# A change to a kernel

A Trainium2 kernel in raw Bass. Each change is traced through the code before it is run; then its result is given, and at the end why.

## The inputs

From the reference program:

~~~python
kernel_name = 'mk_macaron_d2_jaxref_r8_14e3b7'
~~~

The reference program's inputs, by name, type and shape:

~~~text
L0_attn_hidden_states: float32 [4, 512, 128]
L0_attn_attention_mask: float32 [4, 128]
L0_attn_rel_embeddings: float32 [64, 128]
L0_attn_Wq: float32 [128, 128]
L0_attn_bq: float32 [128]
L0_attn_Wk: float32 [128, 128]
L0_attn_bk: float32 [128]
L0_attn_Wv: float32 [128, 128]
L0_attn_bv: float32 [128]
L0_attn_Wo: float32 [128, 128]
L0_attn_bo: float32 [128]
L0_attn_ln_scale: float32 [128]
L0_attn_ln_bias: float32 [128]
L0_ffn_switch_w: float32 [128, 8]
L0_ffn_switch_b: float32 [8]
L0_ffn_w1: float32 [8, 128, 512]
L0_ffn_b1: float32 [8, 512]
L0_ffn_w2: float32 [8, 512, 128]
L0_ffn_b2: float32 [8, 128]
L1_attn_Wk: float32 [128, 128]
L1_attn_bk: float32 [128]
L1_attn_Wq: float32 [128, 128]
L1_attn_bq: float32 [128]
L1_attn_Wv: float32 [128, 128]
L1_attn_bv: float32 [128]
L1_attn_Wp: float32 [128, 128]
L1_attn_bp: float32 [128]
L1_ffn_signatures_raw: float32 [64, 128]
L1_ffn_knot_values: float32 [8]
L1_ffn_temperature: float32 [1]
L1_ffn_compress_w1: float32 [128, 32]
L1_ffn_compress_b1: float32 [32]
L1_ffn_compress_w2: float32 [32, 2]
L1_ffn_compress_b2: float32 [2]
L1_ffn_spline_w1: float32 [64, 2, 16]
L1_ffn_spline_b1: float32 [64, 16]
L1_ffn_spline_w2: float32 [64, 16, 1]
L1_ffn_spline_b2: float32 [64, 1]
L1_ffn_directions: float32 [64, 128]
L1_ffn_norm_gamma: float32 [128]
L1_ffn_norm_beta: float32 [128]
L1_ffn_output_scale: float32 [1]
~~~

## The kernel

This version passes the check below. Parts that the changes do not touch are left out, as marked.

~~~python
# ... lines 1 to 4 stand in the diff
F32 = mybir.dt.float32
BF16 = mybir.dt.bfloat16
I32 = mybir.dt.int32
ALU = mybir.AluOpType
ACT = mybir.ActivationFunctionType
AX = mybir.AxisListType
P = 128
B, S, D = 4, 512, 128
# ... lines 13 to 16 left out
SLOTS = -(-(TILES + EXPERTS - 1) // UNROLL) * UNROLL
# ... lines 18 to 34 left out
HEADS, DH = 16, 8
BUCKETS, MAX_REL = 32, 64
NB = S // 64
WIN = 192
GROUP = 4
GROUPS = HEADS // GROUP
T4 = S // P
# ... lines 42 to 63 left out
RUNS, LEFT, RIGHT, LEFT_ROWS, RIGHT_ROWS = bucket_runs()
USED = sorted({r for run in RUNS for r in run[2:]} | set(LEFT_ROWS) | set(RIGHT_ROWS))
CUT = next(n for n in range(1, len(USED)) if USED[n] != USED[n - 1] + 1)
STRETCHES = [(USED[0], 0, CUT), (USED[CUT], CUT, len(USED) - CUT)]
NP_ = len(USED)
ROW_OF = {p: n for n, p in enumerate(USED)}
HUGE = 3.0e38
TABLE_ROWS = HEADS * NP_
FAR_PITCH = 1280
FAR_LEN = 384
MARGIN = 384
NARROW = 128
LEFT_ROW, RIGHT_ROW = ROW_OF[LEFT_ROWS[0]], ROW_OF[RIGHT_ROWS[0]]
assert LEFT_ROWS[0] == LEFT_ROWS[1] and RIGHT_ROWS[0] == RIGHT_ROWS[1]
TABLE_CHUNKS = 5
CHUNK = TABLE_ROWS // TABLE_CHUNKS
assert CHUNK * TABLE_CHUNKS == TABLE_ROWS and CHUNK % HEADS == 0 and CHUNK <= P
BATCH_CHUNKS = 2 * (TABLE_CHUNKS + 1)
EXT = TABLE_ROWS + P
# ... lines 83 to 89 stand in the diff
        lo, hi = reach.get(pk, (WIN, 0))
        reach[pk] = (min(lo, 64 - d1), max(hi, 128 - d0))
# ... lines 92 to 96 left out
        starts.append(next(c for c in (0, 64, 32) if hi == 0 or (lo >= c and hi <= c + NARROW)))
    groups = []
    for n, c in enumerate(starts):
        if groups and groups[-1][2] == c:
            groups[-1][1] = n + 1
        else:
# ... lines 103 to 108 stand in the diff
    six = np.arange(6)[:, None]
    hot_low, hot_high = (own == six).astype(np.float32), (own == six + 2).astype(np.float32)
    none = np.zeros((6, S), np.float32)
# ... lines 112 to 119 left out
def attention_dram(nc):
    def dram(n, shape, dt=F32):
        return nc.dram_tensor(n, shape, dt).ap()
    return {
        "stack": [dram(f"stacked_{n}", (MARGIN + B * HEADS * 32 * FAR_PITCH,)) for n in "qk"],
        "tab": [dram(f"position_{n}", (B, MARGIN + TABLE_ROWS * S + MARGIN)) for n in "qk"],
        "near": dram("near_terms", (B, P, 64, WIN)),
    }
def clear_semaphores(nc, sems):
    numbers = sorted(s.num for s in sems)
    starts = [n for n in numbers if n - 1 not in numbers]
    ends = [n + 1 for n in numbers if n + 1 not in numbers]
    with nc.Block() as block:
        @block.sync
        def _(sp):
            for first, end in zip(starts, ends):
                sp.sem_clear(range(first, end))
def constants_phase(nc, ctx, x, x_dram, xs_dram):
    def sb(n, shape, dt=F32):
        return ctx.enter_context(nc.sbuf_tensor(f"c_{n}", shape, dt))
    c = {
        "ident": sb("ident", [P, P]),
# ... lines 142 to 153 left out
    filled = ctx.enter_context(nc.semaphore("filled"))
# ... lines 155 to 157 left out
    with nc.sbuf_tensor("c_zeros", [P, SLOTS, D], F32) as zeros, nc.Block() as block:
# ... lines 159 to 197 left out
        last = dve.bn_stats(stats[:, t, :], x[:, t, :])
    done(last)
    for t in range(TILES):
        last = dve.bn_aggr(mv[:, t, :], stats[:, t, :])
# ... lines 202 to 212 left out
        last = engine.tensor_scalar(scaled[:, t, :], y[:, t, :], mv[:, t, 0:1], newton[:, 4, t:t + 1],
                                    ALU.subtract, ALU.mult)
# ... lines 215 to 217 left out
def chain_on(engine, sem):
    count = [0]
    def done(instruction):
        count[0] += 1
# ... lines 222 to 228 stand in the diff
        own_sems = []
        def sb(n, shape, dt=F32):
            return ctx.enter_context(nc.sbuf_tensor(f"{name}_{n}", shape, dt))
        def ps(n, shape, dt=F32):
            return ctx.enter_context(nc.psum_tensor(f"{name}_{n}", shape, dt))
        def sem(n):
            own_sems.append(ctx.enter_context(nc.semaphore(f"{name}_{n}")))
            return own_sems[-1]
        def soft_dma_sem(n):
            return kept.enter_context(nc.semaphore(f"{name}_{n}"))
# ... lines 239 to 243 left out
        xn = sb("xn", [P, TILES, D])
# ... lines 245 to 257 left out
        first = sb("first", [P, TILES])
        onehot = sb("onehot", [P, TILES, EXPERTS])
        onehot_b = sb("onehot_b", [P, TILES, EXPERTS], BF16)
        over = sb("over", [P, EXPERTS, TILES])
        n_slots = sb("n_slots", [P, EXPERTS])
        before = sb("before", [P, EXPERTS, EXPERTS])
# ... lines 264 to 267 left out
        pos = sb("pos", [P, TILES])
# ... lines 269 to 284 left out
        switch_in, weights_in = sem("switch_in"), sem("weights_in")
        chain = sem("chain")
        var_ready, std_ready = sem("var_ready"), sem("std_ready")
        xn_ready, xnT_psum, xnT_ready = sem("xn_ready"), sem("xnT_psum"), sem("xnT_ready")
# ... lines 289 to 322 left out
        with nc.Block() as block:
            @block.sync
            def _(sp):
                sp.dma_start(switch_w[:, :], w["switch_w"]).then_inc(switch_in, 16)
                sp.dma_start(switch_b[:, :], w["switch_b"].unsqueeze(0).partition_broadcast(P)).then_inc(switch_in, 16)
# ... lines 328 to 332 left out
                for dst, src in loads:
                    sp.dma_start(dst, src).then_inc(weights_in, 16)
# ... lines 335 to 340 stand in the diff
                sp.wait_ge(scattered, 16 * TILES)
                def load_tokens(i, j):
# ... lines 343 to 354 left out
            def _(pool):
# ... lines 356 to 370 left out
                for t in range(TILES):
                    pool.indirect_dma_start(
                        yg[:, t, :], None, ys_dram[:, :],
                        bass.IndirectOffsetOnAxis(ap=pos_i[:, t:t + 1], axis=0)).then_inc(gathered[t // 4], 16)
            @block.scalar
            def _(act):
                act.wait_ge(var_ready, 1)
                nc.scalar.activation(newton[:, 0, :], mv[:, :, 1], ACT.Sqrt, bias=c["eps5"][:, 0:1]).then_inc(std_ready, 1)
                for g in range(4):
                    act.wait_ge(xnT_psum, g + 1)
# ... lines 381 to 386 stand in the diff
                        last = nc.scalar.activation(h[:, j, k, :], psU[:, j % 2, k, :], ACT.Gelu_apprx_tanh,
                                                    bias=mine[:, j, SLAB_B1 + k:SLAB_B1 + k + 1])
# ... lines 389 to 401 left out
            def _(dve):
# ... lines 403 to 435 left out
                dve.tensor_copy(pos_i[:, :], pos[:, :]).then_inc(pos_ready, 1)
# ... lines 437 to 439 left out
                dve.tensor_scalar(owner_i[:, :], owner[:, :], float(EXPERTS - 1), None, ALU.min).then_inc(owner_ready, 1)
                dve.wait_ge(b1_psum, 1)
# ... lines 442 to 447 stand in the diff
                def to_ys(i, j):
# ... lines 449 to 466 left out
            def _(pe):
# ... lines 468 to 488 left out
                for t in range(TILES):
                    n = TILES - t
                    last = pe.matmul(ps_rank[:, t + 1:TILES + 1, :], c["ones_b"][:, :],
                                     onehot_b[:, t:t + 1, :].broadcast_to((P, n, EXPERTS)),
                                     start=False, stop=(t == TILES - 1), skip_group_check=True)
# ... lines 494 to 499 stand in the diff
                    pe.transpose(psT[:, j % 2, 0, :], xs[:, j, :], c["ident"][:, :]).then_inc(xsT_psum[j], 1)
# ... lines 501 to 515 left out
                def body(i, steps):
                    for j in steps:
                        if at := behind(i, j, DOWN_LAG):
                            down(*at)
                        if at := behind(i, j, UP_LAG):
                            up(*at)
                        if at := behind(i, j, 0):
# ... lines 523 to 532 stand in the diff
            return ctx.enter_context(nc.sbuf_tensor(f"{name}_{n}", shape, dt))
        def ps(n, shape, dt=F32):
            return ctx.enter_context(nc.psum_tensor(f"{name}_{n}", shape, dt))
        def sem(n):
            own_sems.append(ctx.enter_context(nc.semaphore(f"{name}_{n}")))
            return own_sems[-1]
        GROUPS_ALL = B * GROUPS
# ... lines 540 to 554 stand in the diff
        rows = sb("rows", [P, ROW_BUFS, S])
        v = sb("v", [P, TILES, HEADS, DH + 1])
        rows_q, rows_k = sb("rows_q", [P, NP_ * 64]), sb("rows_k", [P, NP_ * NARROW])
        near = sb("near", [P, 64 * WIN])
        qs, ks = sb("qs", [P, 2, S]), sb("ks", [P, 2, S])
        bias = sb("bias", [P, GROUP, BIAS_COLS])
        prob, neg_top = sb("prob", [P, SLOTS_, S]), sb("neg_top", [P, SLOTS_])
# ... lines 562 to 584 stand in the diff
            sem("scores_psum"), sem("neg_ready"), sem("prob_ready"), sem("turned_psum"))
# ... lines 586 to 592 stand in the diff
            order = [*range(TABLE_CHUNKS), *range(TABLE_CHUNKS + 1, 2 * TABLE_CHUNKS + 1), TABLE_CHUNKS, 2 * TABLE_CHUNKS + 1]
            return order[k]
        def chunk_side(m):
            return m // (TABLE_CHUNKS + 1), m % (TABLE_CHUNKS + 1)
        def late_quad(cn):
            return cn - EARLY + 1
        def view(what, offset, *dims):
            t = what[:, :].tensor
            return bass.AP(t, offset, [(t.shape[1], P), *dims])
        def near_part(engine, q0, q1, between):
            for a in range(q0, q1, 16):
                for rows_, c0, c1 in ((LEFT_ROW, 0, a + 16 + 64 - LEFT), (RIGHT_ROW, a + 64 - RIGHT, WIN)):
                    last = engine.tensor_tensor(
                        view(near, a * WIN + c0, (WIN, 16), (1, c1 - c0)), view(rows_q, rows_ * 64 + a, (1, 16), (0, c1 - c0)),
                        view(rows_k, rows_ * NARROW + c0 - NARROW_AT[rows_], (0, 16), (1, c1 - c0)), ALU.add)
            between(last)
            for d0, d1, pq, pk in RUNS:
                at, width = q0 + 64 - d1, d1 - d0 + 1
                last = engine.tensor_tensor(
                    view(near, q0 * WIN + at, (WIN + 1, q1 - q0), (1, width)),
                    view(rows_q, ROW_OF[pq] * 64 + q0, (1, q1 - q0), (0, width)),
                    view(rows_k, ROW_OF[pk] * NARROW + at - NARROW_AT[ROW_OF[pk]], (1, q1 - q0), (1, width)), ALU.add)
            return last
# ... lines 616 to 637 stand in the diff
                    sp.wait_ge(rows_ready, cn + 1)
                    if k < TABLE_CHUNKS:
                        dst = bass.AP(dram["tab"][side].tensor, b * span + MARGIN + k * CHUNK * S, [(S, CHUNK), (1, S)])
                    else:
                        dst = bass.AP(dram["stack"][side].tensor, MARGIN + b * HEADS * 32 * FAR_PITCH,
                                      [(32 * FAR_PITCH, HEADS), (FAR_PITCH, DH), (1, S)])
                    sp.dma_start(dst, rows[0:chunk_rows(m), cn % ROW_BUFS, :]).then_inc(rows_out[cn % ROW_BUFS], 16)
# ... lines 645 to 669 stand in the diff
                        sp.dma_start(dst[:, n % 2, :], src).then_inc(tiles_in[n % 2], 16)
                def load_bias(n, t):
                    for s in range(2):
                        src = bass.AP(dram["near"].tensor, n * GROUP * (NB * 64 * WIN) + (2 * t + s) * (64 * WIN),
# ... lines 674 to 702 stand in the diff
                        if n >= 2:
                            sp.wait_ge(scores_psum, 16 * (n - 1))
                        if g == 0:
# ... lines 706 to 745 stand in the diff
                    act.wait_ge(var_ready, n)
                    nc.scalar.activation(newton[:, 0, a:e], mv[:, a:e, 1], ACT.Sqrt, bias=c["eps5"][:, 0:1]).then_inc(std_ready, 1)
                def copy_xT(g):
                    act.wait_ge(xT_psum, g + 1)
                    nc.scalar.copy(xnT[:, 4 * g:4 * g + 4, :], ps_t[:, g % 2, :, :]).then_inc(xT_ready, 1)
                def copy_rows(cn, bank):
                    m = chunk_of(cn % BATCH_CHUNKS)
                    n = chunk_rows(m)
                    act.wait_ge(tab_psum, cn + 1)
                    if cn >= ROW_BUFS:
                        act.wait_ge(rows_out[cn % ROW_BUFS], 16 * (cn // ROW_BUFS))
                    nc.scalar.activation(rows[0:n, cn % ROW_BUFS, :], bank[0:n, :], ACT.Identity,
# ... lines 758 to 772 stand in the diff
                for cn in range(2 * TABLE_CHUNKS, EARLY):
                    copy_rows(cn, ps_s[:, cn % 4, :])
                def copy_turned(u):
                    act.wait_ge(turned_psum, u + 1)
                    nc.scalar.copy(probT[:, u // GROUP % 2, u % GROUP, :, :], ps_t[:, u % 2, :, :]).then_inc(copied_act, 1)
# ... lines 778 to 803 left out
            def _(dve):
# ... lines 805 to 812 left out
                def normalise(n, a, e):
# ... lines 814 to 819 left out
                    for t in range(a, e):
                        dve.tensor_scalar(xn[:, t, :], x[:, t, :], mv[:, t, 0:1], newton[:, 4, t:t + 1],
# ... lines 822 to 845 stand in the diff
                                      (ps_c, ps_g)[b % 2][:, :].rearrange("p (t h d) -> p t h d", t=T4, h=HEADS),
# ... lines 847 to 856 stand in the diff
                def add_terms(u):
                    n, t, j = u // 16, u // GROUP % T4, u % GROUP
# ... lines 859 to 868 left out
                def close_heads(q):
# ... lines 870 to 872 left out
                    dve.reciprocal(rate[:, :], by_head[:, :, DH]).then_inc(rates_ready, 1)
                    dve.wait_ge(rates_ready, q + 1)
                    dve.tensor_tensor(heads_out[:, t, n, :].rearrange("p (j d) -> p j d", j=GROUP), by_head[:, :, 0:DH],
                                      rate[:, :].unsqueeze(2).broadcast_to((P, GROUP, DH)), ALU.mult).then_inc(heads_ready, 1)
                for q in range(QUADS + 4):
# ... lines 878 to 883 left out
                    if 3 <= q < QUADS + 3:
# ... lines 885 to 905 stand in the diff
                        pe.wait_ge(xn_ready, t + 1)
# ... lines 907 to 910 left out
                def row_products(cn, bank):
                    b, m = cn // BATCH_CHUNKS, chunk_of(cn % BATCH_CHUNKS)
                    side, k = chunk_side(m)
                    n = chunk_rows(m)
                    pe.matmul(bank[0:n, :], wext[:, side, k * CHUNK:k * CHUNK + n],
# ... lines 916 to 922 stand in the diff
                    row_products(cn, ps_s[:, cn % 4, :])
                for cn in range(2 * TABLE_CHUNKS):
# ... lines 925 to 978 left out
                for q in range(QUADS + 3):
# ... lines 980 to 995 left out
                    if EARLY <= cn < B * BATCH_CHUNKS:
                        if cn == EARLY + 1:
                            pe.wait_ge(rows_ready, cn)
# ... lines 999 to 1005 stand in the diff
        own_sems = []
        def sb(n, shape, dt=F32):
            return ctx.enter_context(nc.sbuf_tensor(f"{name}_{n}", shape, dt))
        def ps(n, shape, dt=F32):
            return ctx.enter_context(nc.psum_tensor(f"{name}_{n}", shape, dt))
        def sem(n):
            own_sems.append(ctx.enter_context(nc.semaphore(f"{name}_{n}")))
            return own_sems[-1]
# ... lines 1014 to 1021 left out
        weights_in, chain = sem("weights_in"), sem("chain")
# ... lines 1023 to 1026 left out
        with nc.Block() as block:
# ... lines 1028 to 1068 left out
            def _(dve):
                done = chain_on(dve, chain)
                dve.wait_ge(weights_in, 64)
# ... lines 1072 to 1077 left out
                normalise_tokens(dve, done, y, (stats, mv, rstd, newton), 1e-7, std_ready, var_ready)
                dve.sem_inc(norm_ready, 1)
# ... lines 1080 to 1090 stand in the diff
    with ExitStack() as ctx:
        own_sems = []
        def sb(n, shape, dt=F32):
            return ctx.enter_context(nc.sbuf_tensor(f"{name}_{n}", shape, dt))
        def ps(n, shape, dt=F32):
            return ctx.enter_context(nc.psum_tensor(f"{name}_{n}", shape, dt))
        def sem(n):
            own_sems.append(ctx.enter_context(nc.semaphore(f"{name}_{n}")))
            return own_sems[-1]
# ... lines 1100 to 1115 left out
        xn = sb("xn", [P, TILES, D])
# ... lines 1117 to 1121 left out
        at = sb("at", [P, TILES * 8])
# ... lines 1123 to 1129 left out
        best, marks, first = sb("best", [P, TILES]), sb("marks", [P, TILES, 8]), sb("first", [P, TILES])
# ... lines 1131 to 1149 left out
        weights_in, sigs_ready, sigsT_psum = sem("weights_in"), sem("sigs_ready"), sem("sigsT_psum")
        score_w_ready = sem("score_w_ready")
        chain = sem("chain")
        var_ready, std_ready = sem("var_ready"), sem("std_ready")
        xn_ready, xnT_psum, xnT_ready = sem("xn_ready"), sem("xnT_psum"), sem("xnT_ready")
# ... lines 1155 to 1358 left out
                        last = pe.transpose(psT[0:SIGS, g % 2, k, :], tile_hot[:, 4 * g + k, :], c["ident"][:, :])
# ... lines 1360 to 1375 left out
def causal_phase(nc, name, x, consts, w):
    c = consts
    scale = float(D) ** -0.5
    with ExitStack() as ctx:
        own_sems = []
        def sb(n, shape, dt=F32):
            return ctx.enter_context(nc.sbuf_tensor(f"{name}_{n}", shape, dt))
        def ps(n, shape, dt=F32):
            return ctx.enter_context(nc.psum_tensor(f"{name}_{n}", shape, dt))
        def sem(n):
            own_sems.append(ctx.enter_context(nc.semaphore(f"{name}_{n}")))
            return own_sems[-1]
        T = S // P
# ... lines 1389 to 1391 left out
        xn = sb("xn", [P, TILES, D])
# ... lines 1393 to 1403 left out
        over = sb("over", [P, 2, S])
# ... lines 1405 to 1411 left out
        weights_in, chain = sem("weights_in"), sem("chain")
        var_ready, std_ready = sem("var_ready"), sem("std_ready")
        xn_ready, xT_psum, xT_ready = sem("xn_ready"), sem("xT_psum"), sem("xT_ready")
# ... lines 1415 to 1572 left out
        clear_semaphores(nc, own_sems)
def network(nc, inputs, out, tables):
    def weights(prefix, *more):
        names = {n[len(prefix):]: a for n, a in inputs.items() if n.startswith(prefix)}
        return {**names, **{n: tables[n] for n in more}}
    sorted_tokens = nc.dram_tensor("sorted_tokens", (SLOTS * P, D), F32).ap()
    sorted_results = nc.dram_tensor("sorted_results", (SLOTS * P, D), F32).ap()
# ... lines 1580 to 1587 stand in the diff
        spline_phase(nc, "l1f1", x, c, weights("L1_ffn_"))
        x_out = ctx.enter_context(nc.semaphore("x_out"))
# ... lines 1590 to 1609 left out
~~~

## The check

Each version is built for the chip and then run in the instruction-level simulator with its race detector on. The run must end, and the outputs must be finite and agree with the reference within bounds. A version can fail by a data race, a semaphore race, a deadlock, NaN or inf, wrong values, a read of memory that it has not written, or a refusal by the build. The simulator fills memory that was never written with NaN and refuses most reads of bytes that still belong to an earlier tile.

## Change 1, to the kernel above

~~~diff
--- before.py
+++ after.py
@@ -1,4 +1,4 @@
-from contextlib import ExitStack
+from contextlib import ExitStack, contextmanager
 import numpy as np
 import concourse.bass as bass
 from concourse import mybir
@@ -83,7 +83,8 @@
 NEAR_AT = {0: 0, 3: 576, 1: 896, 2: 1344}
 BIAS_COLS = 1664
 FIRST_KEY = {t: NEAR_AT[t] - (2 * t - 1) * 64 for t in range(T4)}
-DVE_ROWS = 48
+NEAR_PIECES = ((0, 32), (32, 64))
+TAB_SPAN = 2 * MARGIN + TABLE_ROWS * S
 def narrow_starts():
     reach = {}
     for d0, d1, _, pk in RUNS:
@@ -103,6 +104,10 @@
             groups.append([n, n + 1, c])
     return starts, groups
 NARROW_AT, NARROW_GROUPS = narrow_starts()
+ROWS_CHUNK = CHUNK // HEADS
+NARROW_PIECES = [[(max(n0, k * ROWS_CHUNK), min(n1, (k + 1) * ROWS_CHUNK), c) for n0, n1, c in NARROW_GROUPS
+                  if n0 < (k + 1) * ROWS_CHUNK and n1 > k * ROWS_CHUNK] for k in range(TABLE_CHUNKS)]
+ROW_LOADS = TABLE_CHUNKS + sum(len(p) for p in NARROW_PIECES)
 def host_tables():
     p = np.arange(P)
     own = np.arange(S) // 64
@@ -222,7 +227,7 @@
         instruction.then_inc(sem, 1)
         engine.wait_ge(sem, count[0])
     return done
-def ffn_phase(nc, kept, name, x, consts, w, scratch_dram):
+def ffn_phase(nc, kept, name, x, consts, w, scratch_dram, aside=None):
     c = consts
     xs_dram, ys_dram = scratch_dram
     with ExitStack() as ctx:
@@ -335,6 +340,8 @@
                 for e in range(EXPERTS):
                     sp.dma_start(experts[:, e, SLAB_W2:SLAB_B2].rearrange("p (k d) -> p k d", k=FC),
                                  w["w2"][e].rearrange("(k p) d -> p k d", p=P)).then_inc(weights_in, 16)
+                if aside:
+                    aside.load(sp)
                 sp.wait_ge(weights_in, FFN_LOADS * 16)
                 sp.wait_ge(b1_ready, 1)
                 sp.wait_ge(owner_ready, 1)
@@ -381,6 +388,8 @@
                     nc.scalar.copy(xnT[:, 4 * g:4 * g + 4, :], psT[:, g % 2, :, :]).then_inc(xnT_ready, 1)
                 act.wait_ge(shifted_ready, 1)
                 nc.scalar.activation(exps[:, :, :], shifted[:, :, :], ACT.Exp).then_inc(exps_ready, 1)
+                if aside:
+                    aside.copy(act)
                 def activate(i, j):
                     act.wait_ge(up_ready[j], i + 1)
                     for k in range(FC):
@@ -442,6 +451,8 @@
                 dve.tensor_copy(experts[:, :, SLAB_B1:SLAB], psU[:, 0, 0, 0:EXPERTS * FC].rearrange("p (e k) -> p e k", e=EXPERTS))\
                     .then_inc(b1_ready, 1)
                 done(dve.tensor_scalar(half_gate[:, :], gate[:, :], 0.5, None, ALU.mult))
+                if aside:
+                    aside.shape(dve)
                 def to_xsT(i, j):
                     dve.wait_ge(xsT_psum[j], i + 1)
                     dve.tensor_copy(xsT[:, j, :], psT[:, j % 2, 0, :]).then_inc(xsT_ready[j], 1)
@@ -494,6 +505,8 @@
                 last.then_inc(rank_ready, 1)
                 pe.wait_ge(weights_in, FFN_LOADS * 16)
                 pe.transpose(psU[:, 0, 0, 0:EXPERTS * FC], b1[:, :], c["ident"][0:EXPERTS * FC, 0:EXPERTS * FC]).then_inc(b1_psum, 1)
+                if aside:
+                    aside.multiply(pe)
                 pe.wait_ge(b1_ready, 1)
                 def turn(i, j):
                     pe.wait_ge(xs_in[j], i * 16 + 16)
@@ -523,10 +536,106 @@
                             turn(*at)
                 rounds(pe, body, DOWN_LAG)
         clear_semaphores(nc, own_sems)
-def relative_attend(nc, name, x, xn, heads_out, consts, w, dram):
+class AttentionWeights:
+    LOADS = 8
+    BLOCK_STORES = 2 * B + 4
+    def __init__(self, nc, ctx, name, consts, w, dram):
+        self.nc, self.name, self.w, self.dram, self.ident = nc, name, w, dram, consts["ident"]
+        self.own_sems = []
+        def sb(n, shape):
+            return ctx.enter_context(nc.sbuf_tensor(f"{name}_{n}", shape, F32))
+        def sem(n):
+            self.own_sems.append(ctx.enter_context(nc.semaphore(f"{name}_{n}")))
+            return self.own_sems[-1]
+        self.wext, self.row_bias = sb("wext", [P, 2, EXT]), sb("row_bias", [P, BATCH_CHUNKS])
+        self.wv, self.bv = sb("wv", [P, D]), sb("bv", [P, D])
+        self.loaded, self.blocks_out, self.chain = sem("loaded"), sem("blocks_out"), sem("chain")
+        self.w_turned, self.w_ready, self.pos_psum, self.pext_ready = (
+            sem("w_turned"), sem("w_ready"), sem("pos_psum"), sem("pext_ready"))
+        self.wext_psum, self.wext_copied, self.bias_psum, self.wext_ready = (
+            sem("wext_psum"), sem("wext_copied"), sem("bias_psum"), sem("wext_ready"))
+    @contextmanager
+    def scratch(self):
+        with ExitStack() as ctx:
+            def sb(n, shape):
+                return ctx.enter_context(self.nc.sbuf_tensor(f"{self.name}_{n}", shape, F32))
+            self.wq, self.wk, self.rel = sb("wq", [P, D]), sb("wk", [P, D]), sb("rel", [2 * BUCKETS, D])
+            self.bq, self.bk, self.own_head = sb("bq", [P, 1]), sb("bk", [P, 1]), sb("own_head", [P, HEADS])
+            self.turned_w, self.pos = sb("turned_w", [P, 2 * D + 2 * BUCKETS]), sb("pos", [P, 2 * BUCKETS])
+            self.pext = sb("pext", [P, 2, EXT])
+            self.ps = ctx.enter_context(self.nc.psum_tensor(f"{self.name}_ps", [P, 2, S], F32))
+            yield
+    def load(self, sp):
+        w = self.w
+        for dst, src in ((self.wq, w["Wq"]), (self.wk, w["Wk"]), (self.rel, w["rel_embeddings"]), (self.own_head, w["own_head"]),
+                         (self.bq, w["bq"].unsqueeze(1)), (self.bk, w["bk"].unsqueeze(1)), (self.wv, w["Wv"]),
+                         (self.bv, w["bv"].unsqueeze(0).partition_broadcast(P))):
+            sp.dma_start(dst[:, :], src).then_inc(self.loaded, 16)
+        plain = w["block_rows"].tensor
+        for b in range(B):
+            for side in range(2):
+                dst = bass.AP(self.dram["stack"][side].tensor, MARGIN + (b * HEADS * 32 + 8) * FAR_PITCH,
+                              [(32 * FAR_PITCH, HEADS), (FAR_PITCH, 24), (1, S)])
+                src = bass.AP(plain, side * 24 * S, [(0, HEADS), (S, 24), (1, S)])
+                sp.dma_start(dst, src).then_inc(self.blocks_out, 16)
+        for side in range(2):
+            for edge in (0, MARGIN + TABLE_ROWS * S):
+                sp.dma_start(bass.AP(self.dram["tab"][side].tensor, edge, [(TAB_SPAN, B), (1, MARGIN)]),
+                             bass.AP(plain, 0, [(0, B), (1, MARGIN)])).then_inc(self.blocks_out, 16)
+    def multiply(self, pe):
+        ident = self.ident
+        pe.wait_ge(self.loaded, 16 * self.LOADS)
+        pe.transpose(self.ps[:, 0, 0:D], self.wq[:, :], ident[:, :])
+        pe.transpose(self.ps[:, 0, D:2 * D], self.wk[:, :], ident[:, :])
+        pe.transpose(self.ps[:, 0, 2 * D:2 * D + 2 * BUCKETS], self.rel[:, :], ident[0:2 * BUCKETS, 0:2 * BUCKETS])\
+            .then_inc(self.w_turned, 1)
+        pe.wait_ge(self.w_ready, 1)
+        pe.matmul(self.ps[:, 1, 0:2 * BUCKETS], self.wk[:, :], self.turned_w[:, 2 * D:], start=True, stop=True)\
+            .then_inc(self.pos_psum, 1)
+        pe.wait_ge(self.pext_ready, 1)
+        for side in range(2):
+            lhsT = self.turned_w[:, side * D:side * D + D]
+            if side:
+                pe.wait_ge(self.wext_copied, 1)
+            pe.matmul(self.ps[:, 0, :], lhsT, self.pext[:, side, 0:S], start=True, stop=True).then_inc(self.wext_psum, 1)
+            if side:
+                pe.wait_ge(self.wext_ready, 1)
+            pe.matmul(self.ps[:, 1, 0:EXT - S], lhsT, self.pext[:, side, S:], start=True, stop=True).then_inc(self.wext_psum, 1)
+        pe.wait_ge(self.wext_copied, 2)
+        for m in range(BATCH_CHUNKS):
+            side, k = divmod(m, TABLE_CHUNKS + 1)
+            last = pe.matmul(self.ps[:, 0, m:m + 1], self.pext[:, side, k * CHUNK:k * CHUNK + P], (self.bq, self.bk)[side][:, 0:1],
+                             start=True, stop=True)
+        last.then_inc(self.bias_psum, 1)
+    def shape(self, dve):
+        done = chain_on(dve, self.chain)
+        inv = 1.0 / float(np.sqrt(np.float32(DH * 3)))
+        pos, pext = self.pos, self.pext
+        dve.wait_ge(self.w_turned, 1)
+        dve.tensor_copy(self.turned_w[:, :], self.ps[:, 0, 0:2 * D + 2 * BUCKETS]).then_inc(self.w_ready, 1)
+        dve.wait_ge(self.pos_psum, 1)
+        done(dve.tensor_scalar(pos[:, :], self.ps[:, 1, 0:2 * BUCKETS], self.bk[:, 0:1], inv, ALU.add, ALU.mult))
+        for p0, n0, n in STRETCHES:
+            wide = (P, n, HEADS)
+            last = dve.tensor_tensor(pext[:, 0, n0 * HEADS:(n0 + n) * HEADS].rearrange("p (r h) -> p r h", h=HEADS),
+                                     pos[:, p0:p0 + n].unsqueeze(2).broadcast_to(wide),
+                                     self.own_head[:, :].unsqueeze(1).broadcast_to(wide), ALU.mult)
+        done(last)
+        dve.tensor_copy(pext[:, 1, 0:TABLE_ROWS], pext[:, 0, 0:TABLE_ROWS])
+        dve.tensor_scalar(pext[:, 0, TABLE_ROWS:], self.ident[:, :], inv, None, ALU.mult)
+        dve.tensor_copy(pext[:, 1, TABLE_ROWS:], self.ident[:, :]).then_inc(self.pext_ready, 1)
+    def copy(self, act):
+        for side in range(2):
+            act.wait_ge(self.wext_psum, 2 * side + 1)
+            self.nc.scalar.copy(self.wext[:, side, 0:S], self.ps[:, 0, :]).then_inc(self.wext_copied, 1)
+            act.wait_ge(self.wext_psum, 2 * side + 2)
+            self.nc.scalar.copy(self.wext[:, side, S:], self.ps[:, 1, 0:EXT - S]).then_inc(self.wext_ready, 1)
+        act.wait_ge(self.bias_psum, 1)
+        self.nc.scalar.copy(self.row_bias[:, :], self.ps[:, 0, 0:BATCH_CHUNKS]).then_inc(self.wext_ready, 1)
+def relative_attend(nc, kept, name, x, xn, heads_out, consts, aside, dram):
     c = consts
-    inv = 1.0 / float(np.sqrt(np.float32(DH * 3)))
     ident = c["ident"]
+    wext, row_bias, wv, bv = aside.wext, aside.row_bias, aside.wv, aside.bv
     with ExitStack() as ctx:
         own_sems = []
         def sb(n, shape, dt=F32):
@@ -540,15 +649,7 @@
         QUADS = GROUPS_ALL * T4
         SLOTS_ = 6
         ROW_BUFS = 4
-        EARLY = 2 * BATCH_CHUNKS
-        wq, wk, wv = sb("wq", [P, D]), sb("wk", [P, D]), sb("wv", [P, D])
-        bq, bk, bv = sb("bq", [P, 1]), sb("bk", [P, 1]), sb("bv", [P, D])
-        rel = sb("rel", [2 * BUCKETS, D])
-        own_head = sb("own_head", [P, HEADS])
-        turned_w = sb("turned_w", [P, 2 * D + 2 * BUCKETS])
-        pos = sb("pos", [P, 2 * BUCKETS])
-        wext = sb("wext", [P, 2, EXT])
-        row_bias = sb("row_bias", [P, BATCH_CHUNKS])
+        EARLY = 3 * BATCH_CHUNKS
         stats, mv = sb("stats", [P, TILES, 6]), sb("mv", [P, TILES, 2])
         rstd, newton = sb("rstd", [P, TILES]), sb("newton", [P, 5, TILES])
         xnT = sb("xnT", [P, TILES, P])
@@ -562,23 +663,19 @@
         probT = sb("probT", [P, 2, GROUP, T4, P])
         headT = sb("headT", [P, P])
         rate = sb("rate", [P, GROUP])
-        pext = probT[:, 0, :, :, :].rearrange("p j i q -> p (j i q)")[:, 0:2 * EXT].rearrange("p (s n) -> p s n", s=2)
         ps_s = ps("ps_s", [P, GROUP, S])
         ps_t = ps("ps_t", [P, 2, T4, P])
         ps_c = ps("ps_c", [P, S])
         ps_g = ps("ps_g", [P, S])
-        weights_in, blocks_out = sem("weights_in"), sem("blocks_out")
-        filled, chain, v_ones = sem("filled"), sem("chain"), sem("v_ones")
-        w_turned, w_ready, pos_psum, pext_ready = sem("w_turned"), sem("w_ready"), sem("pos_psum"), sem("pext_ready")
-        wext_psum, wext_ready, bias_psum = sem("wext_psum"), sem("wext_ready"), sem("bias_psum")
+        filled, chain = sem("filled"), sem("chain")
         var_ready, std_ready = sem("var_ready"), sem("std_ready")
         xn_ready, xT_psum, xT_ready = sem("xn_ready"), sem("xT_psum"), sem("xT_ready")
         v_psum, v_ready = sem("v_psum"), sem("v_ready")
         tab_psum, rows_ready = sem("tab_psum"), sem("rows_ready")
         rows_out = [sem(f"rows_out{k}") for k in range(ROW_BUFS)]
-        rows_in, far_out, near_out = sem("rows_in"), sem("far_out"), sem("near_out")
+        rows_in, far_out = sem("rows_in"), sem("far_out")
+        near_out = kept.enter_context(nc.semaphore(f"{name}_near_out"))
         near_steps, near_dve, near_pool = sem("near_steps"), sem("near_dve"), sem("near_pool")
-        near_chain = sem("near_chain")
         tiles_in = [sem(f"tiles_in{k}") for k in range(2)]
         bias_in = [sem(f"bias_in{t}") for t in range(T4)]
         scores_psum, neg_ready, prob_ready, turned_psum = (
@@ -586,7 +683,6 @@
         copied_act, copied_dve = sem("copied_act"), sem("copied_dve")
         weighed, headT_ready, heads_turned, rates_ready, heads_ready = (
             sem("weighed"), sem("headT_ready"), sem("heads_turned"), sem("rates_ready"), sem("heads_ready"))
-        LOADS = 8
         def chunk_rows(m):
             return CHUNK if m % (TABLE_CHUNKS + 1) < TABLE_CHUNKS else P
         def chunk_of(k):
@@ -616,22 +712,7 @@
         with nc.Block() as block:
             @block.sync
             def _(sp):
-                for dst, src in ((wq[:, :], w["Wq"]), (wk[:, :], w["Wk"]), (rel[:, :], w["rel_embeddings"]),
-                                 (own_head[:, :], w["own_head"]), (bq[:, :], w["bq"].unsqueeze(1)), (bk[:, :], w["bk"].unsqueeze(1)),
-                                 (wv[:, :], w["Wv"]), (bv[:, :], w["bv"].unsqueeze(0).partition_broadcast(P))):
-                    sp.dma_start(dst, src).then_inc(weights_in, 16)
-                plain = w["block_rows"].tensor
-                for b in range(B):
-                    for side in range(2):
-                        dst = bass.AP(dram["stack"][side].tensor, MARGIN + (b * HEADS * 32 + 8) * FAR_PITCH,
-                                      [(32 * FAR_PITCH, HEADS), (FAR_PITCH, 24), (1, S)])
-                        src = bass.AP(plain, side * 24 * S, [(0, HEADS), (S, 24), (1, S)])
-                        sp.dma_start(dst, src).then_inc(blocks_out, 16)
-                span = 2 * MARGIN + TABLE_ROWS * S
-                for side in range(2):
-                    for edge in (0, MARGIN + TABLE_ROWS * S):
-                        sp.dma_start(bass.AP(dram["tab"][side].tensor, edge, [(span, B), (1, MARGIN)]),
-                                     bass.AP(plain, 0, [(0, B), (1, MARGIN)])).then_inc(blocks_out, 16)
+                span = TAB_SPAN
                 def store_chunk(cn):
                     b, m = cn // BATCH_CHUNKS, chunk_of(cn % BATCH_CHUNKS)
                     side, k = chunk_side(m)
@@ -645,25 +726,27 @@
                 def wait_stored(count):
                     for k in range(ROW_BUFS):
                         sp.wait_ge(rows_out[k], 16 * len(range(k, count, ROW_BUFS)))
-                def load_rows(b):
-                    at = b * span + MARGIN
-                    t_q, t_k = dram["tab"][0].tensor, dram["tab"][1].tensor
-                    sp.dma_start(view(rows_q, 0, (64, NP_), (1, 64)),
-                                 bass.AP(t_q, at, [(64, P), (HEADS * S, NP_), (1, 64)])).then_inc(rows_in, 16)
-                    for n0, n1, start in NARROW_GROUPS:
+                def load_q_rows(b, k):
+                    r = k * CHUNK // HEADS
+                    sp.dma_start(view(rows_q, r * 64, (64, CHUNK // HEADS), (1, 64)),
+                                 bass.AP(dram["tab"][0].tensor, b * span + MARGIN + r * HEADS * S,
+                                         [(64, P), (HEADS * S, CHUNK // HEADS), (1, 64)])).then_inc(rows_in, 16)
+                def load_k_rows(b, k):
+                    for n0, n1, start in NARROW_PIECES[k]:
                         sp.dma_start(view(rows_k, n0 * NARROW, (NARROW, n1 - n0), (1, NARROW)),
-                                     bass.AP(t_k, at + n0 * HEADS * S + start - 64, [(64, P), (HEADS * S, n1 - n0), (1, NARROW)]))\
-                            .then_inc(rows_in, 16)
-                def store_far(b):
-                    for side in range(2):
-                        for row, first, suffix in ((LEFT_ROW, 8 if side == 0 else 20, side == 0),
-                                                   (RIGHT_ROW, 14 if side == 0 else 26, side == 1)):
-                            col = 128 if suffix else 64 - FAR_LEN
-                            dst = bass.AP(dram["stack"][side].tensor, MARGIN + (b * HEADS * 32 + first) * FAR_PITCH + col,
-                                          [(32 * FAR_PITCH, HEADS), (FAR_PITCH + 64, 6), (1, FAR_LEN)])
-                            src = bass.AP(dram["tab"][side].tensor, b * span + MARGIN + row * HEADS * S + col,
-                                          [(S, HEADS), (64, 6), (1, FAR_LEN)])
-                            sp.dma_start(dst, src).then_inc(far_out, 16)
+                                     bass.AP(dram["tab"][1].tensor, b * span + MARGIN + n0 * HEADS * S + start - 64,
+                                             [(64, P), (HEADS * S, n1 - n0), (1, NARROW)])).then_inc(rows_in, 16)
+                def load_rows(b, m):
+                    (load_q_rows if m < TABLE_CHUNKS else load_k_rows)(b, m % TABLE_CHUNKS)
+                def store_far(b, part):
+                    side, row, first, suffix = ((0, LEFT_ROW, 8, True), (0, RIGHT_ROW, 14, False),
+                                                (1, LEFT_ROW, 20, False), (1, RIGHT_ROW, 26, True))[part]
+                    col = 128 if suffix else 64 - FAR_LEN
+                    dst = bass.AP(dram["stack"][side].tensor, MARGIN + (b * HEADS * 32 + first) * FAR_PITCH + col,
+                                  [(32 * FAR_PITCH, HEADS), (FAR_PITCH + 64, 6), (1, FAR_LEN)])
+                    src = bass.AP(dram["tab"][side].tensor, b * span + MARGIN + row * HEADS * S + col,
+                                  [(S, HEADS), (64, 6), (1, FAR_LEN)])
+                    sp.dma_start(dst, src).then_inc(far_out, 16)
                 def load_tiles(n):
                     for side, dst in enumerate((qs, ks)):
                         src = bass.AP(dram["stack"][side].tensor, MARGIN + n * GROUP * 32 * FAR_PITCH, [(FAR_PITCH, P), (1, S)])
@@ -674,29 +757,26 @@
                                       [(WIN, 64), (NB * 64 * WIN, GROUP), (1, WIN)])
                         at = NEAR_AT[t] + 64 * s
                         sp.dma_start(bias[64 * s:64 * s + 64, :, at:at + WIN], src).then_inc(bias_in[t], 16)
-                def store_near(b, q0, q1):
-                    dst = bass.AP(dram["near"].tensor, b * (P * 64 * WIN) + q0 * WIN, [(64 * WIN, P), (1, (q1 - q0) * WIN)])
-                    sp.dma_start(dst, near[:, q0 * WIN:q1 * WIN]).then_inc(near_out, 16)
+                def wait_chunk(cn):
+                    sp.wait_ge(rows_out[cn % ROW_BUFS], 16 * (cn // ROW_BUFS + 1))
                 for cn in range(2 * TABLE_CHUNKS):
                     store_chunk(cn)
-                wait_stored(2 * TABLE_CHUNKS)
-                sp.wait_ge(blocks_out, 16 * (2 * B + 4))
-                load_rows(0)
-                store_far(0)
-                for cn in range(2 * TABLE_CHUNKS, BATCH_CHUNKS + 2 * TABLE_CHUNKS):
+                    if cn >= 2:
+                        wait_chunk(cn - 2)
+                        load_rows(0, cn - 2)
+                for m in range(2 * TABLE_CHUNKS - 2, 2 * TABLE_CHUNKS):
+                    wait_chunk(m)
+                    load_rows(0, m)
+                sp.wait_ge(aside.blocks_out, 16 * aside.BLOCK_STORES)
+                for part in range(4):
+                    store_far(0, part)
+                for cn in range(2 * TABLE_CHUNKS, EARLY):
                     store_chunk(cn)
-                    if cn == BATCH_CHUNKS + 2:
+                    if cn == BATCH_CHUNKS + 5:
                         wait_stored(BATCH_CHUNKS)
                         sp.wait_ge(far_out, 64)
                         load_tiles(0)
-                sp.wait_ge(near_pool, 1)
-                store_near(0, DVE_ROWS, 64)
-                sp.wait_ge(near_dve, 1)
-                store_near(0, 0, DVE_ROWS)
-                for cn in range(BATCH_CHUNKS + 2 * TABLE_CHUNKS, EARLY):
-                    store_chunk(cn)
                 sp.wait_ge(filled, 1)
-                stored = 2
                 for n in range(GROUPS_ALL):
                     b, g = divmod(n, GROUPS)
                     if n:
@@ -706,40 +786,50 @@
                             sp.wait_ge(far_out, 64 * (b + 1))
                             wait_stored(BATCH_CHUNKS * (b + 1))
                         load_tiles(n)
-                    if g == 0:
-                        sp.wait_ge(near_out, 16 * stored)
                     for t in range(T4):
                         if n:
                             sp.wait_ge(neg_ready, 16 * (n - 1) + 4 * (t + 1))
+                        if g == 0 and t == 0:
+                            sp.wait_ge(near_out, 16 * (len(NEAR_PIECES) + b))
                         load_bias(n, t)
                         for cn in range(EARLY, B * BATCH_CHUNKS):
                             if n and late_quad(cn) == 4 * (n - 1) + t:
                                 store_chunk(cn)
-                    if g == 1 and b + 1 < B:
-                        wait_stored(BATCH_CHUNKS * (b + 1) + 2 * TABLE_CHUNKS)
-                        sp.wait_ge(near_pool, b + 1)
-                        load_rows(b + 1)
-                        store_far(b + 1)
-                    if g == 3 and b + 1 < B:
-                        sp.wait_ge(near_pool, b + 2)
-                        store_near(b + 1, 0, 64)
-                        stored += 1
+                        if g == 0 and b + 1 < B:
+                            if t == 0:
+                                wait_stored(BATCH_CHUNKS * (b + 1) + 2 * TABLE_CHUNKS)
+                                if b == 0:
+                                    sp.wait_ge(near_dve, len(NEAR_PIECES))
+                                else:
+                                    sp.wait_ge(near_pool, b)
+                            for m in range(t, 2 * TABLE_CHUNKS, T4):
+                                load_rows(b + 1, m)
+                        if g == 1 and b + 1 < B:
+                            store_far(b + 1, t)
             @block.gpsimd
             def _(pool):
-                pool.memset(v[:, :, :, :], 1.0).then_inc(v_ones, 1)
+                def store_near(b, q0, q1):
+                    n = (q1 - q0) // 8
+                    dst = bass.AP(dram["near"].tensor, b * (P * 64 * WIN) + q0 * WIN, [(64 * WIN, P), (8 * WIN, n), (1, 8 * WIN)])
+                    pool.dma_start(dst, view(near, q0 * WIN, (8 * WIN, n), (1, 8 * WIN))).then_inc(near_out, 16)
+                pool.wait_ge(xn_ready, T4)
                 pool.memset(bias[:, :, :], 0.0).then_inc(filled, 1)
+                for k, (q0, q1) in enumerate(NEAR_PIECES):
+                    pool.wait_ge(near_dve, k + 1)
+                    store_near(0, q0, q1)
+                steps = 0
                 def between(last):
                     nonlocal steps
                     steps += 1
                     last.then_inc(near_steps, 1)
                     pool.wait_ge(near_steps, steps)
-                steps = 0
-                stored = 2
-                for b in range(B):
-                    pool.wait_ge(rows_in, 16 * (1 + len(NARROW_GROUPS)) * (b + 1))
-                    if b:
-                        pool.wait_ge(near_out, 16 * (b + 1))
-                    near_part(pool, DVE_ROWS if b == 0 else 0, 64, between).then_inc(near_pool, 1)
+                for b in range(1, B):
+                    pool.wait_ge(rows_in, 16 * ROW_LOADS * (b + 1))
+                    pool.wait_ge(near_out, 16 * (len(NEAR_PIECES) + b - 1))
+                    near_part(pool, 0, 64, between).then_inc(near_pool, 1)
+                    pool.wait_ge(near_pool, b)
+                    store_near(b, 0, 64)
+                pool.wait_ge(near_out, 16 * (len(NEAR_PIECES) + B - 1))
             @block.scalar
             def _(act):
                 def root(n, a, e):
@@ -758,15 +848,10 @@
                                          bias=row_bias[0:n, m:m + 1]).then_inc(rows_ready, 1)
                 root(1, 0, T4)
                 copy_xT(0)
-                for side in range(2):
-                    act.wait_ge(wext_psum, side + 1)
-                    nc.scalar.copy(wext[:, side, 0:S], ps_s[:, 2 * side, :])
-                    nc.scalar.copy(wext[:, side, S:], ps_s[:, 2 * side + 1, 0:EXT - S]).then_inc(wext_ready, 1)
-                act.wait_ge(bias_psum, 1)
-                nc.scalar.copy(row_bias[:, :], ps_c[:, 0:BATCH_CHUNKS]).then_inc(wext_ready, 1)
-                act.wait_ge(wext_ready, 3)
+                act.wait_ge(aside.wext_ready, 3)
+                copy_rows(0, ps_s[:, 0, :])
                 root(2, T4, TILES)
-                for cn in range(2 * TABLE_CHUNKS):
+                for cn in range(1, 2 * TABLE_CHUNKS):
                     copy_rows(cn, ps_s[:, cn % 4, :])
                 for g in range(1, 4):
                     copy_xT(g)
@@ -822,24 +907,9 @@
                                           ALU.subtract, ALU.mult).then_inc(xn_ready, 1)
                 statistics(0, T4)
                 normalise(1, 0, T4)
-                dve.wait_ge(w_turned, 1)
-                dve.tensor_copy(turned_w[:, :], ps_t[:, 0, :, :].rearrange("p i q -> p (i q)")[:, 0:2 * D + 2 * BUCKETS])\
-                    .then_inc(w_ready, 1)
+                done(dve.memset(v[:, :, :, DH:], 1.0))
                 statistics(T4, TILES)
-                dve.wait_ge(pos_psum, 1)
-                dve.wait_ge(weights_in, 16 * LOADS)
-                done(dve.tensor_scalar(pos[:, :], ps_t[:, 1, 0, 0:2 * BUCKETS], bk[:, 0:1], inv, ALU.add, ALU.mult))
-                for p0, n0, n in STRETCHES:
-                    wide = (P, n, HEADS)
-                    last = dve.tensor_tensor(pext[:, 0, n0 * HEADS:(n0 + n) * HEADS].rearrange("p (r h) -> p r h", h=HEADS),
-                                             pos[:, p0:p0 + n].unsqueeze(2).broadcast_to(wide),
-                                             own_head[:, :].unsqueeze(1).broadcast_to(wide), ALU.mult)
-                done(last)
-                dve.tensor_copy(pext[:, 1, 0:TABLE_ROWS], pext[:, 0, 0:TABLE_ROWS])
-                dve.tensor_scalar(pext[:, 0, TABLE_ROWS:], ident[:, :], inv, None, ALU.mult)
-                dve.tensor_copy(pext[:, 1, TABLE_ROWS:], ident[:, :]).then_inc(pext_ready, 1)
                 normalise(2, T4, TILES)
-                dve.wait_ge(v_ones, 1)
                 for b in range(B):
                     dve.wait_ge(v_psum, b + 1)
                     dve.tensor_tensor(v[:, T4 * b:T4 * b + T4, :, 0:DH],
@@ -847,10 +917,10 @@
                                       bv[:, :].rearrange("p (h d) -> p h d", h=HEADS).unsqueeze(1).broadcast_to((P, T4, HEADS, DH)),
                                       ALU.add).then_inc(v_ready, 1)
                 def between(last):
-                    last.then_inc(near_chain, 1)
-                    dve.wait_ge(near_chain, 1)
-                dve.wait_ge(rows_in, 16 * (1 + len(NARROW_GROUPS)))
-                near_part(dve, 0, DVE_ROWS, between).then_inc(near_dve, 1)
+                    done(last)
+                dve.wait_ge(rows_in, 16 * ROW_LOADS)
+                for q0, q1 in NEAR_PIECES:
+                    near_part(dve, q0, q1, between).then_inc(near_dve, 1)
                 def copy_turned(u):
                     dve.wait_ge(turned_psum, u + 1)
                     dve.tensor_copy(probT[:, u // GROUP % 2, u % GROUP, :, :], ps_t[:, u % 2, :, :]).then_inc(copied_dve, 1)
@@ -885,21 +955,6 @@
                         close_heads(q - 3)
             @block.tensor
             def _(pe):
-                pe.wait_ge(weights_in, 16 * LOADS)
-                pe.transpose(ps_t[:, 0, 0, :], wq[:, :], ident[:, :])
-                pe.transpose(ps_t[:, 0, 1, :], wk[:, :], ident[:, :])
-                pe.transpose(ps_t[:, 0, 2, 0:2 * BUCKETS], rel[:, :], ident[0:2 * BUCKETS, 0:2 * BUCKETS]).then_inc(w_turned, 1)
-                pe.wait_ge(w_ready, 1)
-                pe.matmul(ps_t[:, 1, 0, 0:2 * BUCKETS], wk[:, :], turned_w[:, 2 * D:], start=True, stop=True).then_inc(pos_psum, 1)
-                pe.wait_ge(pext_ready, 1)
-                for side in range(2):
-                    lhsT = turned_w[:, side * D:side * D + D]
-                    pe.matmul(ps_s[:, 2 * side, :], lhsT, pext[:, side, 0:S], start=True, stop=True)
-                    pe.matmul(ps_s[:, 2 * side + 1, 0:EXT - S], lhsT, pext[:, side, S:], start=True, stop=True).then_inc(wext_psum, 1)
-                for m in range(BATCH_CHUNKS):
-                    side, k = chunk_side(m)
-                    last = pe.matmul(ps_c[:, m:m + 1], pext[:, side, k * CHUNK:k * CHUNK + P], (bq, bk)[side][:, 0:1], start=True, stop=True)
-                last.then_inc(bias_psum, 1)
                 def turn_tokens(g):
                     for k in range(4):
                         t = 4 * g + k
@@ -916,7 +971,7 @@
                               xnT[:, T4 * b:T4 * b + T4, :].rearrange("p t q -> p (t q)"), start=True, stop=True).then_inc(tab_psum, 1)
                 turn_tokens(0)
                 pe.wait_ge(xT_ready, 1)
-                pe.wait_ge(wext_ready, 3)
+                pe.wait_ge(aside.wext_ready, 3)
                 def early(cn):
                     if cn >= 4:
                         pe.wait_ge(rows_ready, cn - 3)
@@ -999,7 +1054,7 @@
                         if 3 <= q:
                             pe.wait_ge(heads_ready, q - 2)
                         row_products(cn, ps_g[:, :])
-        clear_semaphores(nc, own_sems)
+        clear_semaphores(nc, own_sems + aside.own_sems)
 def relative_finish(nc, name, x, xn, heads, consts, w):
     c = consts
     with ExitStack() as ctx:
@@ -1080,11 +1135,11 @@
                 dve.wait_ge(x_shifted_ready, 1)
                 close_tiles(dve, done, range(POOL_TILES_FROM), y, scaled, (mv, newton), ln_scale, x_shifted, x)
         clear_semaphores(nc, own_sems)
-def relative_phase(nc, name, x, consts, w, dram):
+def relative_phase(nc, kept, name, x, consts, aside, w, dram):
     with ExitStack() as ctx:
         xn = ctx.enter_context(nc.sbuf_tensor(f"{name}_xn", [P, TILES, D], F32))
         heads = ctx.enter_context(nc.sbuf_tensor(f"{name}_heads", [P, T4, B * GROUPS, GROUP * DH], F32))
-        relative_attend(nc, f"{name}m", x, xn, heads, consts, w, dram)
+        relative_attend(nc, kept, f"{name}m", x, xn, heads, consts, aside, dram)
         relative_finish(nc, f"{name}f", x, xn, heads, consts, w)
 def spline_phase(nc, name, x, consts, w):
     c = consts
@@ -1580,8 +1635,12 @@
     with ExitStack() as ctx:
         x = ctx.enter_context(nc.sbuf_tensor("x_tokens", [P, TILES, D], F32))
         c = constants_phase(nc, ctx, x, inputs["L0_attn_hidden_states"], sorted_tokens)
-        ffn_phase(nc, ctx, "l0f0", x, c, weights("L0_ffn_"), (sorted_tokens, sorted_results))
-        relative_phase(nc, "l0a", x, c, weights("L0_attn_", "own_head", "block_rows"), attention_dram(nc))
+        attention_w, dram = weights("L0_attn_", "own_head", "block_rows"), attention_dram(nc)
+        with ExitStack() as attention_ctx:
+            aside = AttentionWeights(nc, attention_ctx, "l0w", c, attention_w, dram)
+            with aside.scratch():
+                ffn_phase(nc, ctx, "l0f0", x, c, weights("L0_ffn_"), (sorted_tokens, sorted_results), aside)
+            relative_phase(nc, ctx, "l0a", x, c, aside, attention_w, dram)
         ffn_phase(nc, ctx, "l0f1", x, c, weights("L0_ffn_"), (sorted_tokens, sorted_results))
         spline_phase(nc, "l1f0", x, c, weights("L1_ffn_"))
         causal_phase(nc, "l1a", x, c, weights("L1_attn_", "cos", "sin"))
~~~

### Trace

1. The diff, in order.
- Imports and constants: `contextmanager`; `DVE_ROWS` goes; `NEAR_PIECES` and `TAB_SPAN` come.
- `NARROW_PIECES` cuts the side-1 row loads by table chunk; `ROW_LOADS` counts a batch's row loads.
- `ffn_phase` gets `aside`, with hooks on SP, ACT, DVE and PE.
- `AttentionWeights`: `wext`, `row_bias`, `wv`, `bv`, scratch tiles, a two-bank PSUM tile, nine or more semaphores; it also issues the block and margin stores on `blocks_out`.
- `relative_attend`: the weight set-up goes, `EARLY` becomes 36, `near_out` moves to `kept`.
- SP: row loads and far stores are cut up; the `blocks_out` wait moves; `store_near` moves to Pool.
- Pool: a `xn_ready` wait, near stores, near parts for b = 1..3 only.
- ACT, DVE, PE: set-up removed; `copy_rows(0)` early; `v` ones by DVE.
- The final clear and `network` are rewired.

2. Does the PSUM handshake in `aside` hold? PE puts three transposes in bank 0 and incs `w_turned`; DVE copies them and incs `w_ready`; PE writes bank 1 and incs `pos_psum`; DVE reads it and later incs `pext_ready`. Side 0: bank 0 (`wext_psum` 1), bank 1 (2). ACT copies bank 0 (`wext_copied` 1), then bank 1 (`wext_ready` 1). Side 1 waits `wext_copied` 1 before bank 0 and `wext_ready` 1 before bank 1. The bias products wait `wext_copied` 2. Their `start=True` clears bits and not data, as the Trainium skill's PSUM page says, so the columns already written remain. `wext_ready` ends at 1 + 1 + 1 = 3, the value waited later. Closed.

3. Are DVE's reads of `bk` and `own_head` ordered with their loads? DVE waits `w_turned`, which PE incs after `pe.wait_ge(self.loaded, 16 * self.LOADS)`; eight loads make 128. Closed. Can the hooks deadlock? DVE reaches `shape` after incrementing `b1_ready`; PE reaches `multiply` after incrementing `b1_psum`; ACT reaches `copy` after `exps_ready`. Nothing printed needed by an earlier DVE line comes from a later PE line. The FFN's PSUM tiles are left out, so no bank total can be formed.

4. Does `EARLY = 36` fit the later stores? `late_quad(cn) = cn - 35`, so cn = 36..47 get quads 1..12, stored by SP at n = 1..4. At n = 8 (b = 2) SP waits for 12*3 + 10 = 46 stored chunks; all 48 were issued by n = 4, t = 0. At n = 0 the wait is for 22, at n = 4 for 34, both below 36. Closed.

5. Near-term traffic. DVE's two pieces bring `near_dve` to 1 and 2; Pool stores each, so `near_out` reaches 32. SP at b = 0 waits for 16*2 = 32, both full DMAs. Pool waits 32 before rewriting `near` at b = 1, then 48 and 64. No third store can be issued before 32, so partial increments cannot satisfy the wait wrongly. `load_rows(1)` waits `near_dve` 2; `load_rows(b + 1)` waits `near_pool` b. m = t, t+4, t+8 covers all ten loads. Closed.

6. `rows_out` in the new batch-0 loop: at cn = 5, SP issues store 5, then waits chunk 3, `rows_out[3] >= 16`, while store 7 (same slot) is not yet issued. At cn = 9, chunk 7 needs `rows_out[3] >= 32`. Each wait is exact for its own chunk. But which chunks does each load read?

7. Side 0: `load_q_rows(0, k)` starts at `MARGIN + r * HEADS * S` and takes (64, 128), (8192, rows), (1, 64). The last partition reaches 64*127 + 63 = 8191, inside one 8192-element row. So chunk k alone suffices. Closed.

8. Side 1: `load_k_rows` starts at `n0 * HEADS * S + start - 64` and takes 128 elements at step 64 over 128 partitions. Relative to a row of 8192 elements:
- start 0: from -64 to 64*127 - 64 + 127 = 8191, so 64 elements before the row.
- start 64: from 0 to 64*127 + 127 = 8255, so 64 elements past it.
- start 32: from -32 to 8223, both ends.
Every row's load thus touches a neighbour, or a margin at the ends of the table.

9. Is the neighbour stored when the load goes out? Position 5 + k in `chunk_of` is side 1, chunk k. For chunk 0 the code at cn = 7 has issued stores 5, 6, 7, and `wait_chunk(5)` waits for store 5 only; then `load_rows(0, 5)` runs. If the last row of chunk 0 has start 64 or 32, it reads the first 64 or 32 elements of chunk 1, which store 6 may still be writing. The same holds for chunks 1 to 3 (after the loop, `wait_chunk(8)` precedes `load_rows(0, 8)`, with store 9 in flight). The removed code had `wait_stored(2 * TABLE_CHUNKS)` first. The Trainium skill's DMA page says that two DMAs through one engine are not ordered and only the completion semaphore orders them; so SP issue order does not help.

10. Is the margin stored? For row 0 with start 0 or 32, the load of chunk 0 reads the 64 or 32 elements before the table, written by `aside.load` with `blocks_out`. The last row with start 64 or 32 reads the margin after it. `sp.wait_ge(aside.blocks_out, 16 * aside.BLOCK_STORES)` now stands after all ten `load_rows`; the old code waited before. No printed line before it waits on `blocks_out`. The margin stores were issued a phase earlier, so in time they have probably landed, but no wait establishes it.

11. Can the starts make all of this vanish? `bucket_runs` is left out. To avoid it, row 0 must have start 64, the last row start 0, and the last row of each of chunks 0 to 3 start 0. Start 0 is tried first and holds for rows with d0 >= 0; start 64 is for d1 <= 0. The window is two-sided: the left fill reads its row from column 0, so `LEFT_ROW` needs start 0, and the right fill reads up to `WIN` = 192, so `RIGHT_ROW` needs start 64. If buckets run by sign, either row 0 is on the start-0 side and reads the front margin, or row 0 belongs to the start-64 side. Then that side must end before the end of the first chunk of at most 8 rows, or else some chunk's last row reads into the next one. With offsets to about 63 on each side a layout that escapes all these is unlikely.

12. Batches 1 to 3 wait `wait_stored(BATCH_CHUNKS * (b + 1) + 2 * TABLE_CHUNKS)`, which covers all ten chunks, and the margins are past `blocks_out` by then. `store_far(0, part)` also comes after both. Only batch 0 is exposed.

13. Would the bytes matter? The extra elements lie beyond the ends of a head's sequence, and probably serve columns outside it, so the values could agree. The race detector sees the access itself: a DRAM read by `load_k_rows` against the unfinished store of the next chunk or of the margin, with no wait between. Nothing earlier in the trace fails. The forecast is a data race on `position_k` in batch 0, first met at the first side-1 row loads; the remaining doubt is the unseen bucket layout and the FFN's unseen space.

Verdict before the run: it fails with a data race (chance of passing: 14 in 100).

### Result

The version failed with a data race.

~~~text
RaceCondition: Single-core race (core 0)
READ(position_k) without proper synchronization with prior op WRITE(position_k) that updates l0am_rows_out2 to 32, but this READ only waited on l0am_rows_out2 >= 16. Both are SDMA packets (numbered per (queue, engine) ring, over the whole run, in the order their producers registered them): prior is packets on HWDGE queue of SP (qSPDynamicHW) engines 0,1,2,3,4,5,6,7,8,9,10,11,12,13,14,15 (#81 on engine 0); current is packets on HWDGE queue of SP (qSPDynamicHW) engines 0,1,2,3,4,5,6,7,8,9,10,11,12,13,14,15 (#84 on engine 0): the two DMAs spray these bytes over their engines differently (or the s [cut]
Prior Instruction I-1256 :  SP DMACopy wait:S[l0am_rows_ready]>=7 out=[dt.float32@position_k_set+57728:[[512, 112], [1, 512]]] in=[dt.float32@l0am_rows_set+1024:[[2048, 112], [1, 512]]] queue=qSPDynamicHW mode=Copy oob_is_err=True cce_op=AluOpType.bypass single_packet=False ant_dge_precooked=True  update:S[l0am_rows_out2]+=16
Current Instruction I-1262 :  SP DMACopy wait:S[l0am_rows_out1]>=32 out=[dt.float32@l0am_rows_k_set:[[4480, 128], [128, 7], [1, 128]]] in=[dt.float32@position_k_set+384:[[64, 128], [8192, 7], [1, 128]]] queue=qSPDynamicHW mode=Copy oob_is_err=True cce_op=AluOpType.bypass single_packet=False ant_dge_precooked=True  update:S[l0am_rows_in]+=16
~~~

## Trying a fix

Step 9 found this: I-1262 is `load_rows(0, 5)`, start 64, waiting `l0am_rows_out1` 32; I-1256 is store 6, `l0am_rows_out2` to 32. The repair must wait for the next chunk before each side-1 load, and restore the margin wait of step 10.

~~~diff
--- before.py
+++ after.py
@@ -760,13 +760,15 @@
                 def wait_chunk(cn):
                     sp.wait_ge(rows_out[cn % ROW_BUFS], 16 * (cn // ROW_BUFS + 1))
+                sp.wait_ge(aside.blocks_out, 16 * aside.BLOCK_STORES)
                 for cn in range(2 * TABLE_CHUNKS):
                     store_chunk(cn)
                     if cn >= 2:
                         wait_chunk(cn - 2)
-                        load_rows(0, cn - 2)
+                    if cn >= 3:
+                        load_rows(0, cn - 3)
                 for m in range(2 * TABLE_CHUNKS - 2, 2 * TABLE_CHUNKS):
                     wait_chunk(m)
-                    load_rows(0, m)
-                sp.wait_ge(aside.blocks_out, 16 * aside.BLOCK_STORES)
+                    load_rows(0, m - 1)
+                load_rows(0, 2 * TABLE_CHUNKS - 1)
                 for part in range(4):
                     store_far(0, part)
~~~

Load m now follows the waits for chunks 0 to m + 1, or all ten for m = 9, so both neighbours of every row have landed; the margins are awaited first. The ten loads still run once each, so `ROW_LOADS` holds. Each wait still precedes the next store on its slot, and nothing `blocks_out` needs comes later. What remains is a second race hidden by the first, likely in left-out lines around `EARLY = 36`. Chance of passing: 80 in 100.

The patched version passed the check.

The run confirms that the fault is cured; the patched version was not run on a chip. It orders more than the fault needs: side-0 loads also wait for a next chunk, though step 7 shows one suffices, and the first row store waits for `blocks_out`. That moved wait was not tested alone. "The next chunk before each side-1 load" is too wide: load 9 has none. Left-out lines were only guessed at as a risk.

## Why change 1 failed

The rule that decides it comes from the Trainium skill's DMA page: a DMA that reads what an earlier DMA writes needs that DMA's full completion count, or a full count that lands after its writes, because sharing a queue does not order them. Before the change, `wait_stored(2 * TABLE_CHUNKS)` in front of `load_rows(0)` gave that order for all ten stores at once.

On a chip the read can be stale. The 64 elements are columns past the sequence end for the last head, so damage to the output is unclear (not run).

The trace in hindsight. Step 9 decided it, on step 8's range to 8255 for start 64. Step 11 rested on the left-out `bucket_runs`; the load's source offset 384 settles that the first piece has start 64, so row 0 reads no front margin.

Step 10 goes too far in "no wait establishes it". The margin stores, with slowest dim B = 4, were issued earlier on SP's queue and use the lowest-numbered engines. The full count of a 16-engine row store, awaited by `wait_chunk(5)`, includes an increment from each engine that lands after every earlier write of that engine. Step 13's "or of the margin" falls with it. For the margins, moving the `blocks_out` wait forward is therefore extra order, and the repair did not have to restore it there. Whether the extra values matter stays open.

To carry over. When a wait for all stores of a table is cut into per-chunk waits, compute the first and last elements each windowed load reads and check that the writes of every chunk in that range are ordered before the load by a wait. A wait on the same-numbered chunk is too little if the window crosses its end.
